# A change to a kernel

A Trainium2 kernel in Tile for eight cores. Each change is traced through the code before it is run; then its result is given, and at the end why.

## The inputs

From the reference program:

~~~python
kernel_name = 'mk_hybrid_d1_jaxref_r8_2f8aec'
~~~

The reference program's inputs, by name, type and shape, before any split over the cores:

~~~text
L0_attn_a_x: bfloat16 [16, 512, 128]
L0_attn_a_ln_gamma: bfloat16 [128]
L0_attn_a_ln_beta: bfloat16 [128]
L0_attn_a_W_qkv: bfloat16 [128, 384]
L0_attn_a_b_qkv: bfloat16 [384]
L0_attn_a_W_proj: bfloat16 [128, 128]
L0_attn_a_b_proj: bfloat16 [128]
L0_attn_b_Wq: bfloat16 [128, 128]
L0_attn_b_Wk: bfloat16 [128, 128]
L0_attn_b_Wv: bfloat16 [128, 128]
L0_attn_b_Wo: bfloat16 [128, 128]
L0_ffn_macro_w: bfloat16 [128, 4]
L0_ffn_micro_w: bfloat16 [4, 128, 2]
L0_ffn_gate_w: bfloat16 [8, 128, 256]
L0_ffn_up_w: bfloat16 [8, 128, 256]
L0_ffn_down_w: bfloat16 [8, 256, 128]
~~~

## The kernel

This version passes the check below. Parts that the changes do not touch are left out, as marked.

~~~python
import numpy as np
import ml_dtypes
import concourse.bass as bass
import concourse.tile as tile
from concourse import mybir
BF = mybir.dt.bfloat16
HF = mybir.dt.float16
F32 = mybir.dt.float32
I32 = mybir.dt.int32
AF = mybir.ActivationFunctionType
OP = mybir.AluOpType
AX = mybir.AxisListType
PSUM = bass.MemoryType.PSUM
CORES = ("core_a", "core_b", "hbm")
SCALE = 8 ** (-0.5)
EPS = 1e-5
LIMIT = 75.0
NEG = -1e30
BIG = 3e38
STRIDE = 22
NT = 4
PADT = 528
def input_shard_spec():
    return {"L0_attn_a_x": (CORES, None, None)}
def _consts():
    k = np.arange(128)[:, None]
    q = np.arange(128)[None, :]
    ident = np.eye(128, dtype=np.float32)
    maskd = np.zeros((128, NT, 2, 128), np.float32)
    maskp = np.zeros((128, 2, 3, 21), np.float32)
    for t in range(NT):
        for d, n, dst in ((0, 128, maskd[:, t]), (1, 21, maskp[:, :, t - 1] if t else None)):
            if dst is None:
                continue
# ... lines 35 to 44 left out
    for c in range(5):
        for a in range(120):
            r, m = 5 * c + a // 24, a % 24
            tok = r + STRIDE * m
            if r < STRIDE and tok < 512:
                perm[a, c, tok] = 1.0
    blk = np.zeros((128, 2, 64), np.float32)
# ... lines 52 to 56 left out
    for gk in range(16):
        srt[gk, 128:144] = np.tile([128.0 * (gk // 4 < g) for g in range(4)], 4)
        srt[gk, 144:165] = np.tile([1.0 * (gk // 4 < g) for g in range(1, 4)], 7)
    rest = np.concatenate(
        [(BIG * m).reshape(128, -1) for m in (maskd,)]
        + [np.where(m, 0.0, NEG).reshape(128, -1) for m in (maskp,)]
        + [(BIG * m).reshape(128, -1) for m in (maskr,)]
# ... lines 64 to 66 left out
    )
    cf = np.zeros((128, 136), np.float32)
    cf[0:16, 1] = 128 * (np.arange(16) % 4)
    cf[0:64, 8:72] = np.eye(64)
    cf[:, 72:88] = np.repeat([4, 3, 2, 1], 4)
    cf[:, 88:95] = np.arange(128)[:, None] + 128 * np.arange(7)[None, :]
    cf[:, 120:136] = np.arange(128)[:, None] // 8 == np.arange(16)[None, :]
    cf[:, 96:117] = np.repeat(np.arange(7), 3)
    iota = np.broadcast_to(np.arange(896, dtype=np.float16), (128, 896))
    i = np.arange(512)[:, None]
    j = np.arange(512)[None, :]
# ... lines 78 to 81 left out
    bf = ml_dtypes.bfloat16
    return (ident.astype(np.float16), rest.astype(bf), cf, np.ascontiguousarray(addm).astype(bf), np.ascontiguousarray(iota))
def kernel(tc, ins, outs):
    nc = tc.nc
# ... lines 86 to 93 left out
    with contextlib.ExitStack() as es:
        P = es.enter_context(tc.tile_pool(name="persist", bufs=1))
        W = es.enter_context(tc.tile_pool(name="work", bufs=2))
        EP = es.enter_context(tc.tile_pool(name="epool", bufs=4))
        psa = contextlib.ExitStack()
        psb = es.enter_context(contextlib.ExitStack())
        pools = {
            "ctx": psa.enter_context(tc.tile_pool(name="ps_c", bufs=1, space=PSUM)),
            "mm": psa.enter_context(tc.tile_pool(name="ps_m", bufs=3, space=PSUM)),
            "a": psa.enter_context(tc.tile_pool(name="ps_a", bufs=2, space=PSUM)),
        }
        def pt(shape, dt, name):
            return P.tile(shape, dt, name=name)
        def mm(b, dt=F32, cols=512):
            if "b" in pools:
                return pools["b"].tile([128, cols], dt, name=f"mm{b}", tag=f"m{b}")
            return pools["mm"].tile([128, cols], dt, name="mm", tag="mm")
        TWICE = ("th", "ga", "ga2", "h", "up", "y0", "r", "rb")
        def wt(b, shape, dt, name, tag):
            return W.tile(shape, dt, name=f"{name}{b}", tag=f"{tag}{b}", bufs=2 if tag in TWICE else 1)
        x_d = ins["L0_attn_a_x"]
        x0 = [pt([128, NT, 128], BF, f"x0_{b}") for b in range(2)]
        ident = pt([128, 128], BF, "ident")
        identh = pt([128, 128], HF, "identh")
        cf = pt([128, 136], F32, "cf")
        iota = pt([128, 896], HF, "iota")
        wqkv = pt([128, 384], BF, "wqkv")
        wpa = pt([128, 128], BF, "wpa")
# ... lines 122 to 124 left out
        nc.scalar.dma_start(out=wqkv[:], in_=ins["L0_attn_a_W_qkv"][:, :])
        nc.sync.dma_start(out=rows[:, 0:384], in_=ins["L0_attn_a_b_qkv"][:].unsqueeze(0))
        nc.scalar.dma_start(out=identh[:], in_=ident_d[:, :])
        nc.scalar.dma_start(out=cf[:], in_=cf_d[:, :])
        nc.sync.dma_start(out=rows[:, 384:512], in_=ins["L0_attn_a_ln_gamma"][:].unsqueeze(0))
        nc.sync.dma_start(out=rows[:, 512:640], in_=ins["L0_attn_a_ln_beta"][:].unsqueeze(0))
        nc.sync.dma_start(out=x0[1][:], in_=x_d[1].rearrange("(p t) d -> p t d", t=NT))
        nc.sync.dma_start(out=rows[:, 640:768], in_=ins["L0_attn_a_b_proj"][:].unsqueeze(0))
        nc.sync.dma_start(out=wpa[:], in_=ins["L0_attn_a_W_proj"][:, :])
        nc.sync.dma_start(out=rest[:], in_=rest_d[:, :])
        nc.sync.dma_start(out=iota[:], in_=iota_d[:, :])
        wr = pt([128, 12], BF, "wr")
        gw = pt([128, 8, 256], BF, "gw")
        uw = pt([128, 8, 256], BF, "uw")
        dw = pt([128, 8, 2, 128], BF, "dw")
        with nc.allow_non_contiguous_dma(reason="small router weights"):
            nc.sync.dma_start(out=wr[:, 0:4], in_=ins["L0_ffn_macro_w"][:, :])
            nc.sync.dma_start(
# ... lines 143 to 151 left out
        o = 0
        maskd = rest[:, o : o + 1024].rearrange("p (t k q) -> p t k q", t=NT, k=2)
        o += 1024
        maskp = rest[:, o : o + 126].rearrange("p (k t q) -> p k t q", k=2, t=3)
# ... lines 156 to 167 left out
        mhalf = pt([128, NT], F32, "mhalf")
        nc.gpsimd.memset(mhalf[:], -0.5)
        one = pt([1, 1], BF, "one")
        nc.vector.memset(one[:], 1.0)
        orow = pt([1, 128], BF, "orow")
        nc.vector.memset(orow[:], 1.0)
        ones = pt([128, 128], BF, "ones")
        nc.gpsimd.memset(ones[:], 1.0)
        zrow = pt([128, 512], BF, "zrow")
        nc.vector.memset(zrow[:], 0.0)
# ... lines 178 to 182 left out
        bv = pt([128, 1], BF, "bv")
        nc.gpsimd.tensor_copy(bv[:], cols[:, 2:3])
        nc.gpsimd.tensor_copy(ident[:], identh[:])
        hm = cf[:, 120:136]
        identf = pt([128, 128], F32, "identf")
        nc.gpsimd.tensor_copy(identf[:], identh[:])
        wrc = pt([128, 12], F32, "wrc")
        def make_wrc():
            ps = mm(0)
            nc.tensor.matmul(ps[:, 0:12], lhsT=ones[:], rhs=wr[:], start=True, stop=True)
            nc.vector.scalar_tensor_tensor(wrc[:], ps[:, 0:12], -1.0 / 128, wr[:], OP.mult, OP.add)
        brow = pt([1, 128], BF, "brow")
        def make_brow():
            ps = mm(0)
            nc.tensor.matmul(ps[0:1, 0:128], lhsT=bv[:], rhs=wpa[:], start=True, stop=True)
            nc.vector.tensor_tensor(brow[:], ps[0:1, 0:128], rows[:, 640:768], OP.add)
        chl = pt([128, 2, 2, 12], HF, "chl")
        def make_router():
# ... lines 201 to 217 left out
            ps = mm(0)
            nc.tensor.matmul(ps[:, 0:12], lhsT=bc[:].to_broadcast([128, 128]), rhs=wrc[:], start=True, stop=True)
            yield 0.5
            nc.vector.tensor_copy(bcb[:], ps[:, 0:12])
# ... lines 222 to 227 left out
            yield 0.5
        def residual_logits(b, x, first, act):
            ps = mm(b, BF if first else F32)
            for t in range(NT):
                nc.tensor.transpose(ps[:, 128 * t : 128 * t + 128], x[:, t, :], ident[:] if first else identf[:])
            xT = wt(b, [128, 512], BF if first else F32, "xTf", "xTh" if first else "xTf")
            evac(xT[:], ps[:], act)
            yield 1.0
            pr = mm(b)
# ... lines 237 to 241 left out
            if first:
                nc.vector.tensor_reduce(xl[b][:], pr[:, 0 : 36 * NT].rearrange("p (t i e) -> p t e i", t=NT, i=3), AX.X, OP.add)
                nc.vector.tensor_tensor(xl[b][:], xl[b][:], bcb[:].unsqueeze(1).to_broadcast([128, NT, 12]), OP.add)
            else:
                nc.vector.tensor_copy(xl[b][:], pr[:, 0:48].rearrange("p (t e) -> p t e", t=NT))
# ... lines 247 to 252 left out
        def make_wb():
            ps = mm(0, BF)
            for i, n in enumerate(("Wq", "Wk", "Wv", "Wo")):
                nc.tensor.transpose(ps[:, 128 * i : 128 * i + 128], wb[n][:], ident[:])
            nc.vector.tensor_copy(wtb[:].rearrange("p a b -> p (a b)"), ps[:])
        def evac(dst, src, act):
            if act:
                nc.scalar.activation(dst, src, AF.Copy)
            else:
                nc.vector.tensor_copy(dst, src)
        def layernorm(b, x, a, c, out):
# ... lines 264 to 270 left out
            va = wt(b, [128, NT], F32, name="va", tag="va")
            rs = wt(b, [128, NT], F32, name="rs", tag="rs")
            nc.vector.tensor_scalar(va[:], mv[:, :, 1], a, c, OP.mult, OP.add)
            nc.gpsimd.tensor_tensor(rs[:], va[:], mhalf[:], OP.pow)
            yield 1.4
            xh = wt(b, [128, NT, 128], HF, name="xh", tag="xh")
            for t in range(NT):
                nc.vector.tensor_scalar(xh[:, t, :], x[:, t, :], mv[:, t, 0:1], rs[:, t : t + 1], OP.subtract, OP.mult)
            out.extend((xh, rs))
            yield 1.2
        def transpose4(b, src):
            ps = mm(b, HF)
            for t in range(NT):
                nc.tensor.transpose(ps[:, 128 * t : 128 * t + 128], src[:, t, :], identh[:])
            return ps
        q16 = [pt([128, 16, PADT], HF, f"q16_{b}") for b in range(2)]
        qc = [pt([128, 512], HF, f"qc{b}") for b in range(2)]
        kc = [pt([128, PADT], HF, f"kc{b}") for b in range(2)]
        nm = [pt([16, PADT], BF, f"nm{b}") for b in range(2)]
        def proj_qk(b, wq, wk, xT, biased, act):
            pq = mm(b)
            nc.tensor.matmul(pq[:], lhsT=wq, rhs=xT[:, 0:512], start=True, stop=True)
# ... lines 293 to 297 left out
            else:
                nc.vector.tensor_copy(qc[b][:], pq[:])
            if act and biased:
                nc.scalar.activation(kc[b][:, 0:512], pk[:], AF.Identity, bias=cols[:, 1:2])
            elif act:
                nc.scalar.activation(kc[b][:, 0:512], pk[:], AF.Copy)
            elif biased:
# ... lines 305 to 309 left out
            yield 1.0
        def masks_q(b, biased, act, h0):
            for h in range(h0, 16):
                if h > 8 and h % 2:
                    nc.gpsimd.tensor_scalar(q16[b][:, h, 0:512], qc[b][:], hm[:, h : h + 1], None, OP.mult)
                elif h % 2 and act and not biased:
                    nc.scalar.activation(q16[b][:, h, 0:512], qc[b][:], AF.Copy, scale=hm[:, h : h + 1])
                else:
                    nc.vector.tensor_scalar(q16[b][:, h, 0:512], qc[b][:], hm[:, h : h + 1], None, OP.mult)
                if h % 4 == 3:
                    yield 0.8
        def smm(o_, keys, qs, h, nmq):
            nc.tensor.matmul(o_, lhsT=keys, rhs=qs, start=True, stop=nmq is None)
            if nmq is not None:
                m = o_.shape[0]
                nc.tensor.matmul(o_, lhsT=identh[0:16, h : h + 1].to_broadcast([16, m]), rhs=nmq, start=False, stop=True)
        prods = pt([1, 4, 16], F32, "prods")
        def bound(i, b):
            sq = wt(0, [128, 2, 512], BF, name="sq", tag="sq")
            nc.gpsimd.tensor_tensor(sq[:, 0, :], qc[b][:], qc[b][:], OP.mult)
            nc.gpsimd.tensor_tensor(sq[:, 1, :], kc[b][:, 0:512], kc[b][:, 0:512], OP.mult)
            yield 12.0
            ps = mm(b)
# ... lines 333 to 338 left out
            ps = mm(b)
            nc.tensor.matmul(ps[0:1, 0:64], lhsT=mx[:], rhs=cf[0:64, 8:72], start=True, stop=True)
            yield 0.6
            row = wt(b, [1, 64], F32, name="brw", tag="brw")
# ... lines 343 to 345 left out
        def unsafe():
            fl = wt(0, [1, 1], F32, "bfl", "bfl")
            nc.vector.tensor_reduce(fl[:], prods[:].rearrange("p a b -> p (a b)"), AX.X, OP.max)
            nc.vector.tensor_scalar(send[0][0:1, 512:513], fl[:], (LIMIT / SCALE) ** 2, None, OP.is_gt)
        def true_max(b, addm):
            with tc.For_i(0, NT, 1) as qt:
                qs = wt(0, [128, 16, 128], HF, name="tq", tag="pm")
                nc.vector.tensor_copy(qs[:], q16[b][:, :, bass.ds(qt * 128, 128)])
                mt = wt(0, [128, 16], F32, name="tmt", tag="tmt")
# ... lines 355 to 371 left out
        def new_s(b):
            return pools["b"].tile([128, 512], F32, name=f"s{b}", tag=f"x{b}")
        def new_e():
            return EP.tile([128, 2, 512], BF, name="e", tag="e")
        def new_e1(b):
            return EP.tile([128, 512], BF, name=f"e1{b}", tag=f"e1{b}", bufs=3)
        def ctx_tile(b):
            if "b" in pools:
                return mm(b)
            return pools["ctx"].tile([128, 512], F32, name="ctx", tag="ctx")
        def zero_bank(c, n):
            nc.tensor.matmul(c[:, 0:n], lhsT=zrow[:, 0:128], rhs=zrow[:, 0:n], start=True, stop=False, skip_group_check=True)
        def acc(o_, l, r, last=False):
            nc.tensor.matmul(o_, lhsT=l, rhs=r, start=False, stop=True, skip_group_check=True)
        def out_proj(b, cn, x_in, wo, bias_row, xo, ordered=False):
# ... lines 387 to 428 left out
        def attn_a(b, xo, slow=False, act=False):
# ... lines 430 to 433 left out
            def scores(i):
                g, kt, j = steps[i]
                s = new_s(b) if slow else pools["a"].tile([128, 2, 512], F32, name="sa", tag="sa")
                for jj in range(nh):
                    smm(
                        s[:] if slow else s[:, jj, :], kc[b][:, 128 * kt : 128 * kt + 128], q16[b][:, 4 * g + j + jj, 0:512], 4 * g + j + jj,
                        nm[b][:, 0:512] if slow else None,
                    )
                live["s", i] = s
            def exps(i):
                e = new_e()
                nc.scalar.activation(e[:, 0, :] if slow else e[:], live.pop(("s", i))[:], AF.Exp, scale=SCALE)
                live["e", i] = e
            def pv(i):
                g, kt, j = steps[i]
                if kt == 0 and j == 0:
                    live["c"] = ctx_tile(b)
                    zero_bank(live["c"], 144)
                c = live["c"]
                cv = c[:, 0:144].rearrange("p (t j e) -> p t j e", t=NT, j=4)
                e = live.pop(("e", i))
                for jj in range(nh):
                    for t in range(NT):
                        acc(cv[:, t, j + jj, :], e[:, jj, 128 * t : 128 * t + 128], va_[b][:, kt, 4 * g + j + jj, :])
                if kt == NT - 1 and j + nh == 4:
                    r = wt(b, [128, NT, 4], F32, name="r", tag="r")
                    nc.vector.reciprocal(r[:], cv[:, :, :, 8])
                    nc.vector.tensor_tensor(
                        cn[:, :, 32 * g : 32 * g + 32].rearrange("p t (j d) -> p t j d", j=4),
                        cv[:, :, :, 0:8],
                        r[:].unsqueeze(3).to_broadcast([128, NT, 4, 8]),
                        OP.mult,
                    )
            n = len(steps)
            scores(0)
            for i in range(n):
                if i + 1 < n:
                    scores(i + 1)
                exps(i)
                if i:
                    pv(i - 1)
                if i == (12 if b else 24):
                    yield from residual_logits(b, x0[b], True, act)
                yield 0.95
            pv(n - 1)
            yield 1.0
            yield from out_proj(b, cn, x0[b], wpa[:], brow, xo)
        NS = NT + 3
        gwf = gw[:].rearrange("p e f -> p (e f)")
        uwf = uw[:].rearrange("p e f -> p (e f)")
        dwf = dw[:].rearrange("p e c d -> p (e c d)")
        def ffn(b, x, y, act, early, last=False):
            out = []
            ln = layernorm(b, x, 1.0, EPS, out)
            m = wt(b, [128, NT], F32, name="rm", tag="rm")
            nc.vector.tensor_reduce(m[:], lg[b][:, :, 0:4], AX.X, OP.max)
            eq = wt(b, [128, NT, 4], F32, name="eq", tag="eq")
            nc.vector.tensor_tensor(eq[:], lg[b][:, :, 0:4], m[:].unsqueeze(2).to_broadcast([128, NT, 4]), OP.is_equal)
            desc = cf[:, 72:88]
            nc.vector.tensor_tensor(eq[:], eq[:], desc[:, 0:16:4].unsqueeze(1).to_broadcast([128, NT, 4]), OP.mult)
            nc.vector.tensor_reduce(m[:], eq[:], AX.X, OP.max)
            eq4 = wt(b, [128, NT, 16], BF, name="eq4", tag="eq4")
            nc.vector.tensor_tensor(
                eq4[:], desc.unsqueeze(1).to_broadcast([128, NT, 16]), m[:].unsqueeze(2).to_broadcast([128, NT, 16]), OP.is_equal
            )
            eq1 = eq4[:, :, 0:16:4]
            yield 0.9
            yield next(ln)
            pc = mm(b)
            for t in range(NT):
                nc.tensor.matmul(pc[0:16, 0:1], lhsT=eq4[:, t, :], rhs=ones[:, 0:1], start=t == 0, stop=t == NT - 1)
            yield 0.4
            next(ln)
            full = wt(b, [16, 1], BF, name="full", tag="full")
            nc.vector.tensor_tensor(full[:], pc[0:16, 0:1], cf[0:16, 1:2], OP.is_gt)
            yield 0.4
            pr2 = mm(b)
            nc.tensor.matmul(pr2[:, 0:16].rearrange("p (t g) -> p t g", g=4), lhsT=tri, rhs=eq1, start=True, stop=False, skip_group_check=True)
            for d in range(1, NT):
                nc.tensor.matmul(
                    pr2[:, 4 * d : 16].rearrange("p (t g) -> p t g", g=4), lhsT=ones[:], rhs=eq4[:, 0 : NT - d, 0:16:4],
                    start=False, stop=False, skip_group_check=True,
                )
            nc.tensor.matmul(pr2[:, 0:16], lhsT=full[:].to_broadcast([16, 128]), rhs=gbase, start=False, stop=True, skip_group_check=True)
            pk = mm(b)
            nc.tensor.matmul(pk[0:1, 0:21], lhsT=full[:], rhs=gtile, start=True, stop=True)
            yield 0.5
            rk = wt(b, [128, NT, 4], F32, name="rk", tag="rk")
            nc.vector.tensor_tensor(rk[:], pr2[:, 0:16].rearrange("p (t g) -> p t g", g=4), eq1, OP.mult)
            pos = wt(b, [128, NT], F32, name="pos", tag="pos")
            nc.vector.tensor_reduce(pos[:], rk[:], AX.X, OP.add)
            posh = wt(b, [128, NT], HF, name="posh", tag="posh")
            nc.vector.tensor_copy(posh[:], pos[:])
            gk = wt(b, [1, NS, 3], F32, name="gk", tag="gk")
            nc.vector.tensor_tensor(
                gk[:], pk[0:1, 0:21].rearrange("p (k g) -> p k g", g=3), cf[0:1, 96:117].rearrange("p (k g) -> p k g", g=3), OP.is_le
            )
            gs = wt(b, [1, NS], F32, name="gs", tag="gs")
            nc.vector.tensor_reduce(gs[:], gk[:], AX.X, OP.add)
            gi = wt(b, [1, NS], I32, name="gi", tag="gi")
            nc.vector.tensor_scalar(gi[:], gs[:], 512.0, None, OP.mult)
            next(ln)
            xh, rs = out
            pm = wt(b, [128, NT, 128 * NS], HF, name="pm", tag="pm")
            for t in range(NT):
                nc.vector.tensor_scalar(pm[:, t, :], iota[:], pos[:, t : t + 1], None, OP.is_equal)
                if t == 1:
                    yield 1.0
            pp = mm(b)
            for t in range(NT):
                nc.tensor.matmul(
                    pp[:, 128 * t : 128 * t + 128], lhsT=posh[:, t : t + 1].to_broadcast([128, 128]), rhs=identh[:], start=True, stop=True
                )
            yield 1.0
            posb = wt(b, [128, 512], HF, name="posb", tag="posb")
            evac(posb[:], pp[:], act)
            pmT = wt(b, [128, NS, 512], HF, name="pmT", tag="pmT")
            def scatter_matrix(k):
                eng = nc.vector if k in (1, 3) else nc.gpsimd
                eng.tensor_scalar(pmT[:, k, :], posb[:], cf[:, 88 + k : 89 + k], None, OP.is_equal)
            xs = wt(b, [128, 128 * NS], HF, name="xs", tag="xs")
            for c0, c1 in ((0, 256), (256, 576), (576, 896)):
                px = mm(b)
                for t in range(NT):
                    nc.tensor.matmul(px[:, 0 : c1 - c0], lhsT=xh[:, t, :], rhs=pm[:, t, c0:c1], start=t == 0, stop=t == NT - 1)
                yield 0.6
                evac(xs[:, c0:c1], px[:, 0 : c1 - c0], act)
            w2 = wt(b, [128, NT, 2, 2], HF, name="w2", tag="w2")
            ws = wt(b, [128, NS, 2], F32, name="ws", tag="ws")
            def weights():
                sg = wt(b, [128, NT, 12], F32, name="sg", tag="sg")
                nc.vector.tensor_tensor(sg[:], lg[b][:], rs[:].unsqueeze(2).to_broadcast([128, NT, 12]), OP.mult)
                yield
                nc.scalar.activation(sg[:], sg[:], AF.Exp, scale=-1.0)
                yield
                nc.vector.tensor_scalar(sg[:], sg[:], 1.0, None, OP.add)
                nc.vector.reciprocal(sg[:], sg[:])
                yield
                mw = wt(b, [128, NT, 4], F32, name="mw", tag="mw")
                nc.vector.tensor_scalar(mw[:], sg[:, :, 0:4], 1e-9, None, OP.add)
                nc.vector.reciprocal(mw[:], mw[:])
                nc.vector.tensor_tensor(mw[:], mw[:], sg[:, :, 0:4], OP.mult)
                nc.vector.tensor_tensor(mw[:], mw[:], eq1, OP.mult)
                yield
                us = sg[:, :, 4:12].rearrange("p t (g e) -> p t g e", e=2)
                ud = wt(b, [128, NT, 4], F32, name="ud", tag="ud")
                nc.vector.tensor_tensor(ud[:], us[:, :, :, 0], us[:, :, :, 1], OP.add)
                nc.vector.tensor_scalar(ud[:], ud[:], 1e-9, None, OP.add)
                nc.vector.reciprocal(ud[:], ud[:])
                nc.vector.tensor_tensor(ud[:], ud[:], mw[:], OP.mult)
                yield
                if not last:
                    nc.vector.tensor_scalar(ud[:], ud[:], 0.5, None, OP.mult)
                w = wt(b, [128, NT, 8], F32, name="w", tag="wexp")
                nc.vector.tensor_tensor(
                    w[:].rearrange("p t (g e) -> p t g e", e=2), us, ud[:].unsqueeze(3).to_broadcast([128, NT, 4, 2]), OP.mult
                )
                w2f = wt(b, [128, NT, 2], F32, name="w2f", tag="w2f")
                nc.vector.tensor_reduce(w2f[:], w[:].rearrange("p t (g e) -> p t e g", e=2), AX.X, OP.add)
                nc.vector.tensor_copy(w2[:, :, 0, :], w2f[:])
                nc.vector.tensor_tensor(w2[:, :, 1, :], w2f[:], w2[:, :, 0, :], OP.subtract)
                yield
                pw = mm(b)
                for k in range(NS):
                    for t in range(NT):
                        nc.tensor.matmul(
                            pw[:, 4 * k : 4 * k + 4], lhsT=pm[:, t, 128 * k : 128 * k + 128], rhs=w2[:, t].rearrange("p a e -> p (a e)"),
                            start=t == 0, stop=t == NT - 1,
                        )
                yield
                nc.vector.tensor_reduce(ws[:], pw[:, 0 : 4 * NS].rearrange("p (k a e) -> p k e a", a=2, e=2), AX.X, OP.add)
                yield
            for _ in weights():
                yield 0.5
            ys = wt(b, [128, NS, 128], HF, name="ys", tag="ys")
            rvs = nc.values_load_multi_w_load_instructions(
                gi[0:1, :], engines=(mybir.EngineType.PE,), min_val=0, max_val=1536,
                skip_runtime_bounds_check_because="512 times a count of at most three comparisons",
            )[1]
            yield 1.0
            live = {}
            def gate_up(u):
                k, e = divmod(u, 2)
                gu = new_s(1 - b if last and u % 2 else b) if "b" in pools else mm(b)
                for i, src in enumerate((gwf, uwf)):
                    for f in range(2):
                        nc.tensor.matmul(
                            gu[:, 256 * i + 128 * f : 256 * i + 128 * f + 128], lhsT=src[:, bass.ds(rvs[k] + 256 * e + 128 * f, 128)],
                            rhs=xs[:, 128 * k : 128 * k + 128], start=True, stop=True,
                        )
                live["gu", u] = gu
            def tanh(u):
                if last:
                    a = wt(b, [128, 256], HF, name="a", tag="ga2")
                    nc.scalar.activation(a[:], live["gu", u][:, 0:256], AF.Silu)
                    live["th", u] = a
                    return
                th = wt(b, [128, 256], F32, name="th", tag="th")
                nc.scalar.activation(th[:], live["gu", u][:, 0:256], AF.Tanh, scale=0.5)
                live["th", u] = th
                if act and u % 2:
                    up = wt(b, [128, 256], HF, name="up", tag="up")
                    nc.scalar.activation(up[:], live["gu", u][:, 256:512], AF.Copy)
                    live["up", u] = up
            def hidden(u):
                gu = live.pop(("gu", u))
                if last:
                    h = wt(b, [128, 256], HF, name="h", tag="h")
                    nc.vector.tensor_tensor(h[:], live.pop(("th", u))[:], gu[:, 256:512], OP.mult)
                    live["h", u] = h
                    return
                up = live.pop(("up", u), None)
                a = wt(b, [128, 256], F32 if up is None else HF, name="a", tag="ga" if up is None else "ga2")
                nc.vector.scalar_tensor_tensor(a[:], live.pop(("th", u))[:], 1.0, gu[:, 0:256], OP.add, OP.mult)
                h = wt(b, [128, 256], HF, name="h", tag="h")
                nc.vector.tensor_tensor(h[:], a[:], gu[:, 256:512] if up is None else up[:], OP.mult)
                live["h", u] = h
            def down(u):
                k, e = divmod(u, 2)
                if u == 0 or (not last and e == 0):
                    live["py"] = mm(b)
                py, h = live["py"][:, 256 * (k % 2) : 256 * (k % 2) + 256], live.pop(("h", u))
                for f in range(2):
                    nc.tensor.matmul(
                        py[:, 128 * e : 128 * e + 128], lhsT=h[:, 128 * f : 128 * f + 128],
                        rhs=dwf[:, bass.ds(rvs[k] + 256 * e + 128 * f, 128)], start=f == 0, stop=f == 1,
                    )
                if e == 0:
                    y0 = wt(b, [128, 128], F32, name="y0", tag="y0")
                    if act:
                        nc.scalar.activation(y0[:], py[:, 0:128], AF.Copy, scale=ws[:, k, 0:1])
                    else:
                        nc.vector.tensor_scalar(y0[:], py[:, 0:128], ws[:, k, 0:1], None, OP.mult)
                    live["y0"] = y0
                else:
                    nc.vector.scalar_tensor_tensor(ys[:, k, :], py[:, 128:256], ws[:, k, 1:2], live.pop("y0")[:], OP.mult, OP.add)
            def scatter(k):
                for t in range(NT):
                    acc(live["sc"][:, 128 * t : 128 * t + 128], pmT[:, k, 128 * t : 128 * t + 128], ys[:, k, :])
            if early:
                live["sc"] = ctx_tile(b)
                zero_bank(live["sc"], 512)
            n = 2 * NS
            ahead = 4 if last else 2
            for u in range(ahead):
                gate_up(u)
            tanh(0)
            for u in range(n):
                if u + 1 < n:
                    tanh(u + 1)
                hidden(u)
                if u:
                    down(u - 1)
                if u + ahead < n:
                    gate_up(u + ahead)
                if u % 2 == 0:
                    scatter_matrix(u // 2)
                if early and u > 2 and u % 2:
                    scatter(u // 2 - 1)
                yield 0.9
            yield 0.3
            down(n - 1)
            yield 0.7
            if early:
                scatter(NS - 1)
            if not early:
                live["sc"] = mm(b)
                zero_bank(live["sc"], 512)
                for k in range(NS):
                    scatter(k)
                    if k % 4 == 3:
                        yield 0.9
            sc = live["sc"]
            yield 0.5
            nc.vector.tensor_tensor(y[:], sc[:].rearrange("p (t d) -> p t d", t=NT), x[:], OP.add)
            yield 0.9
        xTb = [pt([128, PADT], HF, f"xTb{b}") for b in range(2)]
        xTr = [pt([128, PADT], HF, f"xTr{b}") for b in range(2)]
        xTs = [pt([128, 4, 32], HF, f"xTs{b}") for b in range(2)]
        krc = [pt([128, PADT], HF, f"krc{b}") for b in range(2)]
        ksb = [pt([128, 8, 32], HF, f"ksb{b}") for b in range(2)]
# ... lines 715 to 717 left out
        def clear_a(b):
            nc.gpsimd.memset(va_[b][:], 1.0)
        def clear_b(b):
            nc.vector.memset(q16[b][:, :, 512:PADT], 0.0)
            nc.vector.memset(kc[b][:, 512:PADT], 0.0)
            nc.vector.memset(nm[b][:, 512:PADT], 0.0)
            nc.vector.memset(vb[b][:], 1.0)
            nc.vector.memset(vr[b][:], 1.0)
            nc.vector.memset(vs[b][:], 0.0)
            for i in range(4):
                nc.vector.memset(vs[b][32 * i : 32 * i + 32, :, i, 8:9], 1.0)
            nc.vector.memset(ksb[b][:], 0.0)
            nc.vector.memset(xTs[b][:], 0.0)
            nc.vector.memset(xTb[b][:, 512:PADT], 0.0)
        def cls(ap, c):
            n = 5 if c < 4 else 2
            if len(ap.shape) == 3:
                return ap.rearrange("p h (m r) -> p h r m", r=STRIDE)[:, :, 5 * c : 5 * c + n, :]
            return ap.rearrange("p (m r) -> p r m", r=STRIDE)[:, 5 * c : 5 * c + n, :]
        def csz(c):
            return 120 if c < 4 else 48
        def pre_b(b, x, act):
            out = []
            yield from layernorm(b, x, 1.0, EPS, out)
            ps = transpose4(b, out[0])
            yield 0.5
            xT = xTb[b]
            evac(xT[:, 0:512].rearrange("d (p t) -> d t p", t=NT), ps[:].rearrange("d (t p) -> d t p", t=NT), act)
            yield 0.8
            yield from proj_qk(b, wtb[:, 0, :], wtb[:, 1, :], xT, False, act)
            wv = wtb[:, 2, :]
            nc.vector.tensor_copy(krc[b][:].rearrange("p (r m) -> p r m", m=24), kc[b][:].rearrange("p (m r) -> p r m", r=STRIDE))
            nc.gpsimd.tensor_copy(xTr[b][:].rearrange("p (r m) -> p r m", m=24), xT[:].rearrange("p (m r) -> p r m", r=STRIDE))
            nc.gpsimd.tensor_copy(xTs[b][:, :, 0:23], xT[:, 21:506:22].unsqueeze(1).to_broadcast([128, 4, 23]))
            nc.vector.tensor_tensor(
                ksb[b][:, :, 0:23], kc[b][:, 21:506:22].unsqueeze(1).to_broadcast([128, 8, 23]),
                hm[:, 8:16].unsqueeze(2).to_broadcast([128, 8, 23]), OP.mult,
            )
            yield from masks_q(b, False, act, 0)
            ps = mm(b)
            for t in range(NT):
                nc.tensor.matmul(ps[:, 128 * t : 128 * t + 128], lhsT=xT[:, 128 * t : 128 * t + 128], rhs=wv, start=True, stop=True)
            yield 0.6
            evac(vb[b][:, :, :, 0:8], ps[:].rearrange("p (t h d) -> p t h d", t=NT, h=16), act)
            yield 0.4
            ps = mm(b)
# ... lines 764 to 767 left out
            yield 0.6
            evac(vr[b][0:120, 0:4, :, 0:8], ps[0:120, 0:256].rearrange("p (c h d) -> p c h d", c=4, h=8), act)
            nc.vector.tensor_copy(vr[b][0:48, 4, :, 0:8], ps[0:48, 256:320].rearrange("p (h d) -> p h d", h=8))
            for i in range(4):
                r = slice(32 * i, 32 * i + 32)
                nc.vector.tensor_copy(vs[b][r, :, i, 0:8], ps[r, 320:384].rearrange("p (g i d) -> p g i d", g=2, i=4)[:, :, i, :])
            yield 1.0
        def attn_b(b, x, xo, slow=False, side=iter(())):
            def mask(o_, m, rhs):
                nc.tensor.matmul(o_, lhsT=ident[0:m, 0:m], rhs=rhs, start=True, stop=False, skip_group_check=True)
            def heads(o_, keys, queries, h0, n, nq, masked):
                nc.tensor.matmul(o_, lhsT=keys, rhs=queries, start=not masked, stop=not slow, skip_group_check=True)
                w = o_.shape[1] // n
                for h in range(n if slow else 0):
                    sel = identh[0:16, h0 + h : h0 + h + 1].to_broadcast([16, o_.shape[0]])
                    nc.tensor.matmul(o_[:, w * h : w * h + w], lhsT=sel, rhs=nq, start=False, stop=True, skip_group_check=True)
            q, kk_, nb = q16[b], kc[b], nm[b]
            es_ = wt(b, [128, 2, 512], BF, name="es", tag="es")
            ep_ = wt(b, [128, 2, 3, 8, 21], BF, name="ep", tag="ep")
            crs = wt(b, [128, 5, 72], BF, name="crs", tag="crs")
            cn = wt(b, [128, NT, 128], HF, name="cn", tag="cn")
            units = [("s", g, 0) for g in range(2)]
            units += [("r", c, x) for c in range(5) for x in range(2 if c < 4 else 1)]
            units += [("p", k, 0) for k in range(2)]
            units += [("d", t, x) for t in range(NT) for x in range(4)]
            live = {}
            def scores(i):
                kind, a, x = units[i]
                s = new_s(b)
                live["s", i] = s
                if kind == "r":
                    n = csz(a)
                    nh = 4 if a < 4 else 8
                    heads(
                        s[0:n, 0 : n * nh], krc[b][:, 120 * a : 120 * a + n], cls(q[:, 4 * x : 4 * x + nh, :], a), 4 * x, nh, cls(nb[:], a), False
                    )
                elif kind == "s":
                    mask(s[:], 128, masks)
                    nc.tensor.matmul(
                        s[:], lhsT=ksb[b][:, 4 * a : 4 * a + 4, :].rearrange("p i n -> p (i n)"), rhs=qc[b][:],
                        start=False, stop=not slow, skip_group_check=True,
                    )
                    if slow:
                        sel = wt(b, [16, 4, 32], BF, name="sel", tag="sel")
                        nc.vector.tensor_copy(sel[:], ident[0:16, 8 + 4 * a : 12 + 4 * a].unsqueeze(2).to_broadcast([16, 4, 32]))
                        nc.tensor.matmul(
                            s[:], lhsT=sel[:].rearrange("p i n -> p (i n)"), rhs=nb[:, 0:512], start=False, stop=True, skip_group_check=True
                        )
                elif kind == "p":
                    mask(s[:, 0:504], 128, maskp[:, a].unsqueeze(2).to_broadcast([128, 3, 8, 21]))
                    for t in range(1, NT):
                        ts = slice(128 * t, 128 * t + 21)
                        heads(
                            s[:, 168 * t - 168 : 168 * t], kk_[:, 128 * t - 128 : 128 * t], q[:, 8 * a : 8 * a + 8, ts], 8 * a, 8, nb[:, ts], True
                        )
                else:
                    ts = slice(128 * a, 128 * a + 128)
                    heads(s[:], kk_[:, ts], q[:, 4 * x : 4 * x + 4, ts], 4 * x, 4, nb[:, ts], False)
            def exps(i):
                kind, a, x = units[i]
                s = live.pop(("s", i))
                if kind == "r":
                    n, w = csz(a), (480 if a < 4 else 384)
                    e = new_e1(b)
                    src, dst = s[0:n, 0:w], e[0:n, 0:w]
                    live["e", i] = e
                elif kind == "s":
                    src, dst = s[:], es_[:, a, :]
                elif kind == "p":
                    src, dst = s[:, 0:504], ep_[:, a].rearrange("p t h q -> p (t h q)")
                else:
                    e = new_e1(b)
                    src, dst = s[:], e[:]
                    live["e", i] = e
                nc.scalar.activation(dst, src, AF.Exp, scale=SCALE)
                if kind == "r":
                    v = dst.rearrange("p (i q) -> p i q", q=n)
                    nc.vector.tensor_tensor(v, v, maskr[0:n, 0:n].unsqueeze(1).to_broadcast([n, w // n, n]), OP.min)
                elif kind == "d":
                    v = dst.rearrange("p (i q) -> p i q", q=128)
                    nc.vector.tensor_tensor(v, v, maskd[:, a, x // 2].unsqueeze(1).to_broadcast([128, 4, 128]), OP.min)
            def pv(i):
                kind, a, x = units[i]
                if kind == "r":
                    if a == 0 and x == 0:
                        live["c"] = ctx_tile(b)
                    c, n, e = live["c"], csz(a), live.pop(("e", i))
                    for i_ in range(4 if a < 4 else 8):
                        h = 4 * x + i_
                        nc.tensor.matmul(
                            c[0:n, 72 * a + 9 * h : 72 * a + 9 * h + 9], lhsT=e[0:n, n * i_ : n * i_ + n], rhs=vr[b][0:n, a, h, :],
                            start=True, stop=True, skip_group_check=True,
                        )
                    if a == 4:
                        nc.vector.tensor_copy(crs[0:120, 0:4, :], c[0:120, 0:288].rearrange("p (c e) -> p c e", c=4))
                        nc.vector.tensor_copy(crs[0:48, 4, :], c[0:48, 288:360])
                elif kind == "d":
                    ts = slice(128 * a, 128 * a + 128)
                    if x == 0:
                        live["c"] = ctx_tile(b)
                        zero_bank(live["c"], 144)
                    c, e = live["c"], live.pop(("e", i))
                    cv = c[:, 0:144].rearrange("p (h e) -> p h e", h=16)
                    for i_ in range(4):
                        acc(cv[:, 4 * x + i_, :], e[:, 128 * i_ : 128 * i_ + 128], vb[b][:, a, 4 * x + i_, :])
                    if x == 1 and a:
                        for h in range(16):
                            acc(cv[0:21, h, :], ep_[:, h // 8, a - 1, h % 8, :], vb[b][:, a - 1, h, :])
                    if x == 2:
                        for g in range(2):
                            acc(c[:, 72 + 36 * g : 108 + 36 * g], es_[:, g, ts], vs[b][:, g].rearrange("p i e -> p (i e)"))
                        for cc in range(5):
                            n = csz(cc)
                            acc(c[:, 0:72], perm[0:n, cc, ts], crs[0:n, cc, :])
                    if x == 3:
                        r = wt(b, [128, 16], F32, name="rb", tag="rb")
                        nc.vector.reciprocal(r[:], cv[:, :, 8])
                        nc.vector.tensor_tensor(
                            cn[:, a, :].rearrange("p (h d) -> p h d", h=16), cv[:, :, 0:8], r[:].unsqueeze(2).to_broadcast([128, 16, 8]), OP.mult
                        )
            n = len(units)
            scores(0)
            for i in range(n):
                if i + 1 < n:
                    scores(i + 1)
                exps(i)
                if i > 1:
                    pv(i - 2)
                if i == 8:
                    yield from residual_logits(b, x, False, True)
                if i == 2 or i > 10 and i % 2:
                    next(side, None)
                yield 0.7
            pv(n - 2)
            yield 0.5
            pv(n - 1)
            yield 1.0
            yield from out_proj(b, cn, x, wtb[:, 3, :], None, xo, True)
        x1, x2 = ([pt([128, NT, 128], F32, f"x{i}_{b}") for b in range(2)] for i in (1, 2))
        x3 = x1
        send = [pt([128, 514], BF, f"send{b}") for b in range(2)]
        x4 = [t[:, 0:512].rearrange("p (t d) -> p t d", t=NT) for t in send]
        for b in range(2):
            nc.vector.memset(send[b][:, 512:514], 0.0)
        def run(*gens):
            for gen in gens:
                for _ in gen:
                    pass
        def merge(*gens):
            live = [[t, i, gen] for i, (t, gen) in enumerate(gens)]
            while live:
                a = min(live)
                try:
                    a[0] += next(a[2])
                except StopIteration:
                    live.remove(a)
        def scaled(f, gen):
            for t in gen:
                yield f * t
        def call(f, *args):
            f(*args)
            yield 0.0
        def seq(*gens):
            for gen in gens:
                yield from gen
        def switch_pools():
            psa.close()
            pools["b"] = psb.enter_context(tc.tile_pool(name="ps_b", bufs=2, space=PSUM))
        p0 = pre_a(0)
        for _ in range(7):
            next(p0)
        clear_a(0)
        merge(
# ... lines 941 to 952 left out
        def gather(b):
            with tc.collective(replica_groups=[list(range(8))], shared_outs=[every[:]], sems=1) as cc:
                (recv,) = cc.sems
                cc.remote_dma_broadcast_einops(every[:], send[b][:], remote_sem=recv, repeat="R p f -> S p R f")
                cc.wait_inc(recv, 16, acquire=[every[:]])
            for i in range(2):
                eng = nc.sync if i == 0 else nc.scalar
                eng.dma_start(out=outv[b, :, 4 * i : 4 * i + 4], in_=every[:, 4 * i : 4 * i + 4, 0:512])
        gather(0)
        fl = wt(0, [1, 1], F32, "anyf", "anyf")
# ... lines 963 to 978 left out
~~~

## The check

Each version is built for the chip and then run in the instruction-level simulator with its race detector on. The run must end, and the outputs must be finite and agree with the reference within bounds. A version can fail by a data race, a semaphore race, a deadlock, NaN or inf, wrong values, a read of memory that it has not written, or a refusal by the build. The simulator fills memory that was never written with NaN and refuses most reads of bytes that still belong to an earlier tile. Tile gives a tile its slot at its first write; tiles of one tag take their slots in the order in which the code first writes them, while other ready work may be reordered; a deadlock over slots is found when the kernel is built. The race detector takes semaphore waits and drains, with what follows from them, as order. Queue order serves between TensorE's matmuls and transposes, except in the row-tile case below; on another engine it does not order a compute instruction's write after an earlier compute instruction's read, whatever the distance. It also counts as data races, when nothing orders them, two engines on one PSUM bank and 32-partition quadrant, reads included; two matmuls from different row tiles of one tiling mode into one bank and quadrant; and two Pool instructions in which different Q7 cores both read or both write the same 16 partitions, the cores being counted from each operand's start partition. A wait on an engine's compute instruction covers its earlier compute instructions. Most reads of SBUF or PSUM bytes last written under another tensor's name are refused, padding included.

## Change 1, to the kernel above

~~~diff
--- before.py
+++ after.py
@@ -845,7 +845,7 @@
                     nc.vector.tensor_tensor(v, v, maskr[0:n, 0:n].unsqueeze(1).to_broadcast([n, w // n, n]), OP.min)
                 elif kind == "d":
                     v = dst.rearrange("p (i q) -> p i q", q=128)
-                    nc.vector.tensor_tensor(v, v, maskd[:, a, x // 2].unsqueeze(1).to_broadcast([128, 4, 128]), OP.min)
+                    (nc.gpsimd if x % 2 else nc.vector).tensor_tensor(v, v, maskd[:, a, x // 2].unsqueeze(1).to_broadcast([128, 4, 128]), OP.min)
             def pv(i):
                 kind, a, x = units[i]
                 if kind == "r":
~~~

### Trace

1. The diff has one hunk, in `exps(i)` of `attn_b`, branch `kind == "d"`. The in-place minimum on `v` (a view of the `e1{b}` tile, bf16, SBUF) against `maskd[:, a, x // 2]` moves to `nc.gpsimd` when `x % 2` is 1 and stays on `nc.vector` when it is 0. No shape, tag, bank, index or pool changes. The conditional picks an engine only; the call's arguments are the same.

2. Trips by hand. `units` holds 2 "s", 9 "r" (2 for each of c = 0..3, 1 for c = 4), 2 "p" and 16 "d", 29 in all; the "d" units are i = 13..28. At i = 13 (a=0, x=0) VectorE is used; i = 14 (a=0, x=1) goes to Pool with mask k=0; i = 20 (a=1, x=3) goes to Pool with k=1; the last, i = 28 (a=3, x=3), goes to Pool. So 8 of 16 units per call move, and heads 4x..4x+3 get the same mask half as before.

3. Are the operands legal on Pool? `e = new_e1(b)` comes from `EP`, an SBUF pool; `maskd = rest[:, o : o + 1024]` is a slice of a tile filled by `nc.sync.dma_start(out=rest[:], in_=rest_d[:, :])`. `s`, the PSUM tile, is read only by the activation. The Trainium skill's PSUM page bars GpSimd from PSUM, and no PSUM operand reaches this line. Closed by `EP.tile([128, 512], BF, ...)`.

4. Are the shape and operation acceptable? `v` is [128, 4, 128], step 1 inside; the mask is [128, 128] with an inserted step-0 dimension of 4, giving [128, 4, 128]. Partitions come from dimension 0, start 0, on all operands. Pool already runs `tensor_tensor` with `OP.mult` and `OP.pow`, and a broadcast input in the `xTs` copy. `OP.min` on Pool has no other use in the printed lines, and the Trainium skill does not list which ALU operations Pool takes; its engine table puts add, mul and max on a tile as slower there, not impossible. This stays a small residual risk.

5. Could the values change? The mask holds 0 or 3e38, finite in bf16. The minimum selects one of two bf16 inputs, so the output needs no new rounding; an overflowed exponential against 0 gives 0, as on VectorE. Nothing accumulates, so the low-precision check is not touched.

6. Is the order ACT, Pool, PE kept? The activation writes `e`; Pool reads and writes it; `pv(i)` reads it in `acc(cv[:, 4 * x + i_, :], e[:, 128 * i_ : ...], ...)`. All go through one tile, so the dependencies are tracked and the waits become ACT to Pool and Pool to PE. The block is no `tile_critical`, and no hand-written wait counts VectorE.

7. Does a slot get reused under Pool? `e1{b}` has `bufs=3`. At i = 17 the activation takes the slot of e(14), whose `pv(14)` was issued in trip 16. Release depends on every accessor, Pool's minimum included, and PE's read already follows Pool's write. Could this cycle? First writes remain the ACT activations, in the same code order, and Pool's instruction opens no tile. `pv` trails by two, so three slots still suffice.

8. Pool neighbours: interleaved work may put `scatter_matrix`, `masks_q` or copies beside these minima. Do different Q7 cores share partitions? Each operand here starts at partition 0 with 128 partitions, so core k touches 16k..16k+15 for both read and write. The neighbours printed (`pmT[:, k, :]`, `q16[b][:, h, 0:512]`, `xTr`) also start at 0. A stall of the `maskd` read behind these is only delay. In-place access within one instruction is element by element at identical addresses, so no shifted overlap arises.

9. VectorE's minimum for x even and Pool's for x odd work on different `e` tiles at once, sharing only the read-only `maskd`. The shared port pair makes one wait for the other, which costs time and no correctness. The reads of `maskd` are read against read in SBUF, not PSUM.

10. The slow call to `attn_b` sits in left-out lines (963 to 978), so how its conditional block lists engines is unseen; the verdict does not rest on it.

11. Weighing: no fault was found on the printed lines. The riskiest new access is Pool's in-place write of `e` before PE reads it, closed by the tracked tile passed to `acc(...)` in `pv`. The remaining doubt is a builder rule about `OP.min` on Pool. The forecast is that the version passes.

Verdict before the run: it passes the check (chance of passing: 85 in 100).

### Result

The version was refused by the build.

~~~text
AssertionError: tensor_tensor on nc.gpsimd: min with in0 dt.bfloat16, in1 dt.bfloat16 and out dt.bfloat16 has no Pool-engine datapath: with a floating-point out the Pool engine runs only pow, or add, subtract and mult on floating-point inputs (neuron-cc: NCC_IBIR766 "the Pool engine only supports pow/add/subtract/mult for float TensorTensor", or NCC_IXCG966 / NCC_IXCG083 when in0 is a 32- or 64-bit integer); use nc.vector.tensor_tensor
~~~

## Trying a fix

The message refuses `tensor_tensor` on `nc.gpsimd` with `min`, both inputs and out bfloat16: with a floating-point out, Pool runs only pow, add, subtract and mult. The changed line in `exps(i)` asks for exactly that when `x % 2` is 1, first at i = 14. Other printed Pool `tensor_tensor` calls use mult or pow. A repair that keeps odd units on Pool has to mask them by a permitted operation. Mult needs a 0/1 mask, since 3e38 times an exponential can overflow. It also needs finite exponentials: infinity times 0 is NaN, where min gives 0. With `slow` set, the subtracted maximum likely ignores masked scores, which may then overflow, so that path must keep VectorE's min. The mask can be derived once beside `maskd`, leaving `OP.min` and 3e38 intact for even units.

~~~diff
--- before.py
+++ after.py
@@ -152,4 +152,7 @@
         o = 0
         maskd = rest[:, o : o + 1024].rearrange("p (t k q) -> p t k q", t=NT, k=2)
+        maskd01 = pt([128, 1024], BF, "maskd01")
+        nc.vector.tensor_scalar(maskd01[:], rest[:, 0:1024], 0.0, None, OP.is_gt)
+        maskdm = maskd01[:].rearrange("p (t k q) -> p t k q", t=NT, k=2)
         o += 1024
         maskp = rest[:, o : o + 126].rearrange("p (k t q) -> p k t q", k=2, t=3)
@@ -846,5 +849,8 @@
                 elif kind == "d":
                     v = dst.rearrange("p (i q) -> p i q", q=128)
-                    (nc.gpsimd if x % 2 else nc.vector).tensor_tensor(v, v, maskd[:, a, x // 2].unsqueeze(1).to_broadcast([128, 4, 128]), OP.min)
+                    if x % 2 and not slow:
+                        nc.gpsimd.tensor_tensor(v, v, maskdm[:, a, x // 2].unsqueeze(1).to_broadcast([128, 4, 128]), OP.mult)
+                    else:
+                        nc.vector.tensor_tensor(v, v, maskd[:, a, x // 2].unsqueeze(1).to_broadcast([128, 4, 128]), OP.min)
             def pv(i):
                 kind, a, x = units[i]
~~~

Pool now gets a bf16 mult, which the message permits. `is_gt` turns 3e38 into 1 and 0 into 0, so finite exponentials come out exactly as from min. The new persistent tile takes 2048 bytes per partition, and the full SBUF total is not printed, but the printed tiles leave room. An overflow on the fast path would give NaN, yet the `LIMIT` test likely sends such inputs to the slow path, which keeps min. These risks look small. Chance of passing: 88 in 100.

The patched version passed the check.

The run confirms that the build takes a bf16 mult on Pool and that the outputs agree; the patched version was not run on a chip. It cures the fault. Odd units of the slow path give up Pool, on a guess at left-out lines. "finite exponentials come out exactly as from min" holds only up to the mask's 3e38, which min also enforces as a cap. That inputs with overflowing scores go to the slow path also rests on left-out lines, and behaviour with such scores is not shown.

## Why change 1 failed

The rule comes from the message: for a floating-point output, the build lets a Pool `tensor_tensor` use only pow, or add, subtract and mult on floating-point inputs. Before the change the minimum stood on `nc.vector`, outside that rule. The refusal involves no run order or timing.

On a chip. The build refuses this version, so no program exists and nothing reaches a chip.

The trace in hindsight. Step 4 went wrong. It asked whether the operation is acceptable and answered from neighbours: "Pool already runs `tensor_tensor` with `OP.mult` and `OP.pow`", leaving `OP.min` as "a small residual risk". It treated two accepted operations as evidence for a third. Its reading of the Trainium skill's engine table, that add, mul and max on a tile are slower on Pool and not impossible, concerns speed for elementwise work; it settles nothing about min on bf16.

The printed code gave a hint: Pool's printed `tensor_tensor` calls use only mult and pow, while both printed minima, on `maskr` and `maskd`, sit on `nc.vector` in the kernel before the change. That hint alone does not state the rule; the exact list is known only from the message.

Step 3 closed operand legality by memory space alone, which is true but not the deciding test. Step 11 named the write before PE's read as the riskiest access. It also named a builder rule about `OP.min` on Pool as the remaining doubt, which was the deciding point, but still forecast a pass; that forecast was false. The ordering and slot arguments of steps 6 and 7 agree with the pass of the patched version, which keeps Pool's in-place write of `e` for odd units when `slow` is not set.

To carry over. When a `tensor_tensor` moves to Pool, check its ALU operation together with the dtypes: with a floating-point output the build takes only pow, or add, subtract and mult on floating-point inputs. A bf16 `tensor_tensor` min cannot move to Pool as it stands. It can stay on VectorE or be rewritten in a permitted operation, such as, for exponentials, mult by a 0/1 mask where all values are finite and the kept ones are not above the cap that the min applied.
